# A change to a kernel

A Trainium2 kernel in raw Bass. Each change is traced through the code before it is run; then its result is given, and at the end why.

## The inputs

The reference program's inputs, by name, type and shape:

~~~text
x: float32 [8, 128, 512]
itok_B_1_7: int32 [8]
itok_Bx16_0_63: int32 [8, 16]
itok_B_207_1644: int32 [8]
L0_cond_weight: float32 [512, 512]
L0_cond_bias: float32 [512]
L0_cond_lora_a_weights: float32 [8, 16, 512]
L0_cond_lora_b_weights: float32 [8, 512, 16]
L0_cond_scaling_factors: float32 [8]
L0_attn_w_qkv: float32 [768, 512]
L0_attn_b_qkv: float32 [768]
L0_attn_w_dense: float32 [512, 512]
L0_attn_b_dense: float32 [512]
L0_cond2_Wq: float32 [4096, 512]
L0_cond2_Wk: float32 [1024, 512]
L0_cond2_Wv: float32 [1024, 512]
L0_cond2_Wo: float32 [512, 4096]
L0_cond2_q_norm_w: float32 [128]
L0_cond2_k_norm_w: float32 [128]
L0_cond2_k_cache: float32 [64, 32, 8, 128]
L0_cond2_v_cache: float32 [64, 32, 8, 128]
L0_ffn_W: float32 [512, 512]
L0_ffn_b: float32 [512]
L0_ffn_A: float32 [64, 512]
L0_ffn_B: float32 [512, 64]
L0_ffn_gate_w: float32 [4, 512]
L0_ffn_gate_b: float32 [4]
~~~

## The kernel

This version passes the check below. Parts that the changes do not touch are left out, as marked.

~~~python
from contextlib import ExitStack
import numpy as np
import concourse.bass as bass
from concourse import mybir
ALU = mybir.AluOpType
ACT = mybir.ActivationFunctionType
AX = mybir.AxisListType
F32 = mybir.dt.float32
F32R = mybir.dt.float32r
BF16 = mybir.dt.bfloat16
I32 = mybir.dt.int32
P = 128
B, S, D = 8, 128, 512
KT = D // P
H1, G1, D1 = 32, 8, 16
R1 = 16
C1 = 8
QKV1 = (H1 + 2 * G1) * D1
G, REP, HD = 8, 4, 128
PAGES, PSIZE, NPP = 64, 32, 16
L = PSIZE * NPP
LT = L // P
NT = LT + 1
# ... lines 24 to 29 stand in the diff
MAXR, NR = 64, 4
W3 = D + NR + MAXR
def wait(eng, sem, value):
    if isinstance(value, int) and value <= 0:
        return
    eng.wait_ge(sem, value)
def hold(eng):
    eng.nop(nofuse=True)
def wide(ap, n):
# ... lines 39 to 45 stand in the diff
        ps = ctx.enter_context(nc.psum_tensor("a_ps", [P, 8, 512], F32))
        SC, PT, CTX, M0, M1, M2 = (0, 1), (2, 3), 4, 5, 6, 7
        NQK = H1 + G1
        wc = sb("wc", [P, KT, D])
        wq = sb("wq", [P, KT, QKV1])
        wd = sb("wd", [P, KT, D])
        b_cond = sb("b_cond", [P, KT])
        b_qkv = sb("b_qkv", [P, QKV1])
        b_dense = sb("b_dense", [P, D])
        cos = sb("cos", [P, D1])
        sin = sb("sin", [P, D1])
# ... lines 57 to 63 stand in the diff
        xt = sb("xt", [P, KT, P])
        xin = sb("xin", [P, D])
        low = sb("low", [R1, P])
        yt = sb("yt", [P, KT, P])
        qkv = sb("qkv", [P, QKV1])
        rope_a = sb("rope_a", [P, NQK, D1])
# ... lines 70 to 76 stand in the diff
        mx = sb("mx", [P, H1])
# ... lines 78 to 92 stand in the diff
        qt_ps, kt_ps, qt_sb, bd_sb = sem("qt_ps"), sem("kt_ps"), sem("qt_sb"), sem("bd_sb")
# ... lines 94 to 109 stand in the diff
        rest = ((blocks, "blocks"), (causal, "causal"), (wd, "wd"), (b_dense, "b_dense"))
        load_tables, table_angles, table_products, table_sines = tables(nc, ctx, t, consts)
        @block.sync
        def _(sp):
            sp.dma_start(adapters[:], t["adapters"]).then_inc(ids_in, 16)
            sp.dma_start(pages[:], t["pages"]).then_inc(ids_in, 16)
            def load(b):
                wait(sp, yt_ps, b)
                wait(sp, low_sb, b)
                sp.dma_start(xt[:], t["xt"][:, :, bass.ds(b, 1), :].rearrange("p k b s -> p k (b s)")).then_inc(xt_in, 16)
                a = sp.value_load(adapters[0:1, bass.ds(b, 1)], min_val=0, max_val=7)
                sp.dma_start(la[:], t["la"][bass.ds(a, 1)].rearrange("a (k p) r -> p (a k) r", p=P)).then_inc(xt_in, 16)
                sp.dma_start(lb[:], t["lb"][bass.ds(a, 1)].rearrange("a r o -> (a r) o")).then_inc(xt_in, 16)
                sp.dma_start(ls[:], t["ls"][bass.ds(a, 1)].rearrange("a r o -> (a r) o")).then_inc(xt_in, 16)
            def load_in(b):
                wait(sp, xb_sb, b)
                sp.dma_start(xin[:], t["x"][bass.ds(b, 1)].rearrange("b s d -> (b s) d")).then_inc(xin_in, 16)
# ... lines 127 to 137 stand in the diff
                for dst, name in part:
                    sp.dma_start(dst[:], t[name]).then_inc(signal, 16)
# ... lines 140 to 154 stand in the diff
            def low_rank(a):
                pe.wait_ge(xt_in, 64 * (a + 1))
                wait(pe, xl_sb, a - 2)
                for k in range(KT):
# ... lines 159 to 164 stand in the diff
                    for k in range(KT):
                        pe.matmul(ps[:, M1, o * P:(o + 1) * P], wc[:, k, o * P:(o + 1) * P], xt[:, k],
# ... lines 167 to 178 stand in the diff
            def turn(a):
                pe.wait_ge(rope_done, a + 1)
                for k in range(KT):
                    mm = pe.transpose(ps[:, M1, k * P:(k + 1) * P], qr[:, k * P:(k + 1) * P], ident[:])
                mm.then_inc(qt_ps, 1)
                flat = kr[:].rearrange("p g j d -> p (g j d)")
                for k in range(KT):
                    mm = pe.transpose(ps[:, M2, k * P:(k + 1) * P], flat[:, k * P:(k + 1) * P], ident[:])
                mm.then_inc(kt_ps, 1)
            def scores(b, c):
                if c == 0:
                    pe.wait_ge(qt_sb, b + 1)
                if c % 2 == 0:
                    pe.wait_ge(bd_sb, KT * b + c // 2 + 1)
                wait(pe, masked, 8 * b + c - 1)
# ... lines 194 to 223 stand in the diff
                    mm = pe.matmul(ps[:, M0, :], cxt[:, k], wd[:, k], start=k == 0, stop=k == KT - 1)
                mm.then_inc(de_ps, 1)
            def turn_x1(d):
                pe.wait_ge(x1_sb, d + 1)
                for k in range(KT):
# ... lines 229 to 286 stand in the diff
                act.wait_ge(low_ps, a + 1)
# ... lines 288 to 295 stand in the diff
            def qt_out(a):
                act.wait_ge(qt_ps, a + 1)
                wait(act, sc_ps, 8 * a)
# ... lines 299 to 363 stand in the diff
                dve.tensor_tensor(qr[:], rope_a[:, 0:H1].rearrange("p h d -> p (h d)"),
                                  rope_b[:, 0:H1].rearrange("p h d -> p (h d)"), ALU.add)
                shape = [P, G1, 4, D1]
# ... lines 367 to 372 stand in the diff
                    dve.tensor_tensor(bd[:, k], over(ps[:, M2, k * P:(k + 1) * P], 8), wide(blocks[:], P), ALU.mult).then_inc(bd_sb, 1)
            def mask(b, c):
                dve.wait_ge(sc_ps, 8 * b + c + 1)
                wait(dve, exp_done, 8 * b + c - 1)
                hold(dve)
                for j in range(4):
                    h = 4 * c + j
                    op = dve.tensor_tensor_reduce(sm[:, c % 2, j], ps[:, SC[c % 2], j * P:(j + 1) * P], causal[:], 1.0, MASKED,
                                                  ALU.add, ALU.max, mx[:, h:h + 1])
                op.then_inc(masked, 1)
                dve.wait_ge(masked, 8 * b + c + 1)
# ... lines 384 to 456 stand in the diff
                pool.tensor_tensor(rope_a[:], qk, over(cos[:], NQK), ALU.mult)
# ... lines 458 to 481 stand in the diff
    sem = lambda n: ctx.enter_context(nc.semaphore("t_" + n))
    lens = sb("lens", [P, B], I32)
    lenf = sb("lenf", [P, B])
    key_row = sb("key_row", [P, NT * P])
    token = sb("token", [P, 1])
    inv = sb("inv", [P, HD // 2])
    norms = sb("norms", [P, 2, HD])
# ... lines 489 to 495 left out
    loaded, step, sines = sem("loaded"), sem("step"), sem("sines")
# ... lines 497 to 530 left out
    def table_sines(act):
        act.wait_ge(step, 9)
        act.activation(sine[:], angle[:], ACT.Sin).then_inc(sines, 1)
        act.activation(half_sine[:], angle[:], ACT.Sin, scale=0.5).then_inc(sines, 1)
    return load_tables, table_angles, table_products, table_sines
def phase2_consts(nc, ctx):
    sb = lambda n, s, d: ctx.enter_context(nc.sbuf_tensor(n, s, d))
    return (sb("mask_row", [P, B, NT * P], BF16),
            sb("cw", [P, B, 2, HD], F32), sb("sw", [P, B, 2, HD], F32))
class Item:
# ... lines 541 to 544 left out
        return Item(self.g, self.b + k)
    def before(self):
        if isinstance(self.n, int) and self.n == 0:
            return None
# ... lines 549 to 555 stand in the diff
        sem = lambda n: ctx.enter_context(nc.semaphore("b_" + n))
        ps = ctx.enter_context(nc.psum_tensor("b_ps", [P, 8, 512], F32))
        SC, PT, OT, SM, PJQ, PJK = 0, 2, 4, 5, 6, 7
        NK = NT * P
        CUT = NK // 2
        LEAD = 512 - CUT
        half = sb("half", [P, REP + 1])
        wo_h, wo_l = sb("wo_h", [P, REP, D], F32R), sb("wo_l", [P, REP, D], F32R)
        ck = sb("ck", [P, L])
# ... lines 565 to 574 left out
        sm = sb("sm", [P, 2, NK])
        pf = sb("pf", [P, 2, NK])
        mx, nb = sb("mx", [P, 2, REP]), sb("nb", [P, 2, REP])
        rs, ri = sb("rs", [P, 2, REP]), sb("ri", [P, 2, REP])
        p_h, p_l = sb("p_h", [P, NT, REP * P], F32R), sb("p_l", [P, NT, REP * P], F32R)
        o_h, o_l = sb("o_h", [P, REP * P], F32R), sb("o_l", [P, REP * P], F32R)
        const_sb = sem("const_sb")
        ck_in, cv_in = sem("ck_in"), sem("cv_in")
        wqh_sb, wql_sb, wkvh_sb, wkvl_sb = sem("wqh_sb"), sem("wql_sb"), sem("wkvh_sb"), sem("wkvl_sb")
        woh_sb, wol_sb = sem("woh_sb"), sem("wol_sb")
        k_ps, q_ps, qt_ps, kn_ps = sem("k_ps"), sem("q_ps"), sem("qt_ps"), sem("kn_ps")
        sc_ps, pt_ps, pv_ps, wo_ps = sem("sc_ps"), sem("pt_ps"), sem("pv_ps"), sem("wo_ps")
        qsq_sb, ksq_sb, vnh_sb, vnl_sb = sem("qsq_sb"), sem("ksq_sb"), sem("vnh_sb"), sem("vnl_sb")
        ms_sb, rstd_sb = sem("ms_sb"), sem("rstd_sb")
        qab_sb, qr_sb, kab_sb, kab2_sb, kr_sb = sem("qab_sb"), sem("qr_sb"), sem("kab_sb"), sem("kab2_sb"), sem("kr_sb")
        qth_sb, qtl_sb, kch_sb, kcl_sb = sem("qth_sb"), sem("qtl_sb"), sem("kch_sb"), sem("kcl_sb")
        knh_sb, knl_sb, vch_sb, vcl_sb = sem("knh_sb"), sem("knl_sb"), sem("vch_sb"), sem("vcl_sb")
        mx_sb, nb_sb, exp_sb, ri_sb, pn_sb = sem("mx_sb"), sem("nb_sb"), sem("exp_sb"), sem("ri_sb"), sem("pn_sb")
        ph_sb, pl_sb = sem("ph_sb"), sem("pl_sb")
        oh_sb, ol_sb, h_sb = sem("oh_sb"), sem("ol_sb"), sem("h_sb")
# ... lines 595 to 597 left out
        def slots(eng, slot):
# ... lines 599 to 601 left out
            def head(g):
                for b in range(B):
                    m = Item(g, b)
                    one, two = m.ahead(1), m.ahead(2)
# ... lines 606 to 617 left out
        def _(sp):
            def chunk(g, c):
                if c < KT:
                    wait(sp, wol_sb, KT * (g - 1) + c + 1)
                else:
                    wait(sp, wql_sb, KT * (g + 1))
                    wait(sp, wkvl_sb, g + 1)
                if isinstance(g, int) and g == G:
                    src = t["w3"][c:c + 1]
                else:
                    src = t["w2"][bass.ds(g, 1), c] if c < KT else t["wo2"][bass.ds(g, 1), c - KT]
# ... lines 629 to 643 stand in the diff
                if m and m.b == 7 and one:
                    for c in range(KT, 2 * KT):
                        chunk(m.g + 1, c)
                if not m and one:
                    for c in range(KT, 2 * KT):
                        chunk(0, c)
            slots(sp, slot)
        @block.tensor
        def _(pe):
# ... lines 653 to 656 left out
            def project(m, bank, cols, done):
                for k in range(KT):
                    if m.b == 0 and done is q_ps:
                        pe.wait_ge(wql_sb, KT * m.g + k + 1)
                    mm = three(ps[:, bank, 0:cols.stop - cols.start], (x1t_h[:, m.b, k], x1t_l[:, m.b, k]),
                               (w_h[:, k, cols], w_l[:, k, cols]), k == 0, k == KT - 1)
                mm.then_inc(done, 1)
            def project_q(m):
                wait(pe, qtl_sb, m.n)
                project(m, PJQ, slice(0, REP * HD), q_ps)
            def project_kv(m):
                wait(pe, knl_sb, m.n)
                if m.b == 0:
                    pe.wait_ge(wkvl_sb, m.g + 1)
                project(m, PJK, slice(REP * HD, QKV2), k_ps)
            def turn_q(m):
                pe.wait_ge(qr_sb, m.n + 1)
                for h in range(REP):
                    mm = pe.transpose(ps[:, PJQ, h * P:(h + 1) * P], ra[:, h], ident[:])
                mm.then_inc(qt_ps, 1)
            def turn_new(m):
                pe.wait_ge(kr_sb, m.n + 1)
                pe.transpose(ps[:, PJK, 0:P], ka[:], ident[:]).then_inc(kn_ps, 1)
            def scores(m, h):
# ... lines 681 to 687 left out
                for bank, place, keys in ((SC, slice(LEAD, 512), slice(0, CUT)), (SC + 1, slice(0, CUT), slice(CUT, NK))):
                    mm = three(ps[:, bank, place], (qt_h[:, k, q], qt_l[:, k, q]), (kt_h[:, k, keys], kt_l[:, k, keys]))
                mm.then_inc(sc_ps, 1)
            def turn_probs(m, h):
                pe.wait_ge(pn_sb, REP * m.n + h + 1)
                wait(pe, pl_sb, REP * m.n + h)
                for i in range(NT):
                    mm = pe.transpose(turned_row[:, i], pf[:, h % 2, i * P:(i + 1) * P], ident[:])
                mm.then_inc(pt_ps, 1)
# ... lines 697 to 799 left out
            def exponent(m, h):
                act.wait_ge(nb_sb, REP * m.n + h + 1)
                wait(act, pt_ps, REP * m.n + h - 1)
                act.activation(pf[:, h % 2], sm[:, h % 2], ACT.Exp, bias=nb[:, m.b % 2, h:h + 1],
                               scale=rstd[:, m.b % 4, h:h + 1], accum_out=rs[:, m.b % 2, h:h + 1]).then_inc(exp_sb, 1)
# ... lines 805 to 890 left out
            def invert(m, h):
                dve.wait_ge(exp_sb, REP * m.n + h + 1)
                k = m.b % 2
                dve.reciprocal(ri[:, k, h:h + 1], rs[:, k, h:h + 1]).then_inc(ri_sb, 1)
                dve.wait_ge(ri_sb, REP * m.n + h + 1)
                hold(dve)
                dve.tensor_scalar(pf[:, h % 2], pf[:, h % 2], ri[:, k, h:h + 1], None, ALU.mult).then_inc(pn_sb, 1)
# ... lines 898 to 1011 left out
def phase3(nc, t, ident, w_h, w_l, hacc, x1_dram, out):
    with ExitStack() as ctx:
        sb = lambda n, s, d=F32: ctx.enter_context(nc.sbuf_tensor("c_" + n, s, d))
        sem = lambda n: ctx.enter_context(nc.semaphore("c_" + n))
        ps = ctx.enter_context(nc.psum_tensor("c_ps", [P, 8, 512], F32))
        HT, F, GL, LO = (0, 1), (2, 3), (4, 5), (6, 7)
# ... lines 1018 to 1023 left out
        x1 = sb("x1", [P, B, D])
# ... lines 1025 to 1036 left out
        lowt_ps, lowt_sb, xb_sb, y_sb = sem("lowt_ps"), sem("lowt_sb"), sem("xb_sb"), sem("y_sb")
# ... lines 1038 to 1053 left out
            def turn(b):
                wait(pe, htl_sb, b - 1)
                for i in range(KT):
                    mm = pe.transpose(ps[:, HT[b % 2], i * P:(i + 1) * P], hacc[:, b, i * P:(i + 1) * P], ident[:])
                mm.then_inc(ht_ps, 1)
# ... lines 1059 to 1072 left out
            def low_rank(b):
                k = b % 2
                pe.wait_ge(low_sb, b + 1)
                wait(pe, lowt_sb, b - 1)
                pe.transpose(ps[0:MAXR, LO[k], 0:P], low[:, k], ident[:]).then_inc(lowt_ps, 1)
# ... lines 1078 to 1094 left out
        def _(act):
# ... lines 1096 to 1101 left out
            for b in range(B):
                act.wait_ge(lowt_ps, b + 1)
                act.activation(lowt[:, b % 2], ps[0:MAXR, LO[b % 2], 0:P], ACT.Copy).then_inc(lowt_sb, 1)
# ... lines 1105 to 1107 left out
        def _(dve):
# ... lines 1109 to 1113 left out
            for b in range(B):
                k = b % 2
                dve.wait_ge(gl_ps, b + 1)
                dve.tensor_tensor(sc[:, k], ps[:, GL[k], 0:NR], b_gate[:], ALU.add).then_inc(sc_sb, 1)
# ... lines 1118 to 1120 left out
                dve.scalar_tensor_tensor(out=weight[:, k], in0=sc[:, k], scalar=top[:, k:k + 1], in1=first[:],
                                         op0=ALU.is_ge, op1=ALU.mult).then_inc(weight_sb, 1)
# ... lines 1123 to 1126 left out
                dve.scalar_tensor_tensor(out=low[:, k], in0=most[:], scalar=expert[:, k:k + 1], in1=ps[:, GL[k], NR:NX],
                                         op0=ALU.is_ge, op1=ALU.mult).then_inc(low_sb, 1)
# ... lines 1129 to 1131 left out
                dve.wait_ge(xb_sb, b + 1)
                wait(dve, stored[k], 16 * (b // 2))
                dve.tensor_tensor(y[:, k], ps[:, F[k], :], x1[:, b], ALU.add).then_inc(y_sb, 1)
        @block.gpsimd
        def _(pool):
            pool.wait_ge(weights_in, 16 * len(weights))
            pool.wait_ge(x1_in, 16)
            for b in range(B):
                pool.tensor_tensor(x1[:, b], x1[:, b], b_ffn[:], ALU.add).then_inc(xb_sb, 1)
def build_program(nc, t, out):
    x1_dram = nc.dram_tensor("x1", [B, S, D], F32).ap()
    kv_dram = nc.dram_tensor("kv_of_batch", [B, G, NPP, 2 * HD * PSIZE], F32).ap()
    with ExitStack() as ctx:
# ... lines 1145 to 1161 stand in the diff
    arange = lambda n: np.arange(n, dtype=np.float32)
    t = {}
    t["x"] = f(i["x"])
    t["xt"] = f(i["x"].reshape(B, S, KT, P).transpose(3, 2, 0, 1))
    rows = lambda w: f(w.T.reshape(KT, P, w.shape[0]).transpose(1, 0, 2))
    t["wc"] = rows(i["L0_cond_weight"])
# ... lines 1168 to 1170 left out
    t["ls"] = f(np.broadcast_to(i["L0_cond_scaling_factors"].reshape(8, 1, 1), (8, R1, 1)))
    t["adapters"] = f(i["itok_B_1_7"].reshape(1, B))
    t["pages"] = f(i["itok_Bx16_0_63"].reshape(1, B * NPP))
    def by_kind(w):
        w = w.reshape(G1, 6, D1, *w.shape[1:])
        return np.concatenate([w[:, 0:4].reshape(H1 * D1, *w.shape[3:]), w[:, 4].reshape(G1 * D1, *w.shape[3:]),
# ... lines 1177 to 1183 stand in the diff
    t["sin"] = f(np.concatenate([-np.sin(freqs), np.sin(freqs)], 1).astype(np.float32))
    t["causal"] = np.where(np.tri(S, dtype=bool), np.float32(0), np.float32(MASKED))
    t["blocks"] = np.kron(np.eye(8, dtype=np.float32), np.ones((D1, 1), np.float32))
    t["ident"] = np.eye(P, dtype=np.float32)
    heads = lambda w, n: w.reshape(G, n * HD, D)
    w2 = np.concatenate([heads(i["L0_cond2_Wq"], REP), heads(i["L0_cond2_Wk"], 1), heads(i["L0_cond2_Wv"], 1)], 1)
# ... lines 1190 to 1204 left out
    turned = i["L0_cond2_k_cache"].transpose(0, 2, 3, 1).reshape(PAGES, G, HD * PSIZE)
    values = i["L0_cond2_v_cache"].transpose(0, 2, 1, 3).reshape(PAGES, G, PSIZE * HD)
# ... lines 1207 to 1219 left out
~~~

## The check

Each version is built for the chip and then run in the instruction-level simulator with its race detector on. The run must end, and the outputs must be finite and agree with the reference within bounds. A version can fail by a data race, a semaphore race, a deadlock, NaN or inf, wrong values, a read of memory that it has not written, or a refusal by the build. The simulator fills memory that was never written with NaN and refuses most reads of bytes that still belong to an earlier tile.

## Change 1, to the kernel above

~~~diff
--- before.py
+++ after.py
@@ -24,6 +24,7 @@
 QKV2 = (REP + 2) * HD
 SCALE2 = 1.0 / float(np.sqrt(HD))
 EPS = 1e-6
+EARLY = 6
 MASKED = -1e30
 TWO_PI = (6.28125, 0.0019350051879882812, 3.019916050e-07)
 RANKS = (8, 16, 32, 64)
@@ -39,7 +40,10 @@
     return ap.unsqueeze(2).broadcast_to([ap.shape[0], ap.shape[1], n])
 def over(ap, n):
     return ap.unsqueeze(1).broadcast_to([ap.shape[0], n, ap.shape[1]])
-def phase1(nc, t, x1t_h, x1t_l, ident, consts, raw, raw_in, x1_dram, kv_dram):
+def gather(sp, t, pages, kv_dram, gathered, n):
+    page = sp.value_load(pages[0:1, n:n + 1], min_val=0, max_val=PAGES - 1)
+    sp.dma_start(kv_dram[n // NPP, :, n % NPP], t["kv"][bass.ds(page, 1)].rearrange("a g n -> (a g) n")).then_inc(gathered, 16)
+def phase1(nc, t, x1t_h, x1t_l, ident, consts, raw, raw_in, x1_dram, kv_dram, pages, gathered):
     with ExitStack() as ctx:
         sb = lambda n, s, d=F32: ctx.enter_context(nc.sbuf_tensor("a_" + n, s, d))
         sem = lambda n: ctx.enter_context(nc.semaphore("a_" + n))
@@ -57,7 +61,6 @@
         causal = sb("causal", [P, P])
         blocks = sb("blocks", [P, 8])
         adapters = sb("adapters", [1, B], I32)
-        pages = sb("pages", [1, B * NPP], I32)
         la = sb("la", [P, KT, R1])
         lb = sb("lb", [R1, D])
         ls = sb("ls", [R1, 1])
@@ -70,7 +73,7 @@
         rope_b = sb("rope_b", [P, NQK, D1])
         qr = sb("qr", [P, D])
         kr = sb("kr", [P, G1, 4, D1])
-        v = sb("v", [P, G1, D1])
+        vz = sb("vz", [P, G1, 2, D1])
         qt = sb("qt", [P, KT, P])
         bd = sb("bd", [P, KT, 8, P])
         sm = sb("sm", [P, 2, 4, P])
@@ -78,15 +81,13 @@
         nb = sb("nb", [P, H1])
         rs = sb("rs", [P, H1])
         ri = sb("ri", [P, H1])
-        pr = sb("pr", [P, 2, 4, P])
-        pt = sb("pt", [P, 2, 4, P])
-        cx = sb("cx", [P, D])
+        pr = sb("pr", [P, 4, 4, P])
+        pt = sb("pt", [P, 8, 4, P])
         cxt = sb("cxt", [P, KT, P])
-        xb = sb("xb", [P, D])
+        xb = sb("xb", [P, 2, D])
         x1 = sb("x1", [P, D])
         cond_in, qkv_in, rest_in, ids_in = sem("cond_in"), sem("qkv_in"), sem("rest_in"), sem("ids_in")
         xt_in, xin_in = sem("xt_in"), sem("xin_in")
-        gathered = sem("gathered")
         low_ps, low_sb, yt_ps, yt_sb = sem("low_ps"), sem("low_sb"), sem("yt_ps"), sem("yt_sb")
         q_ps, kv_ps, qkv_sb = sem("q_ps"), sem("kv_ps"), sem("qkv_sb")
         rope_ab, rope_done, v_sb = sem("rope_ab"), sem("rope_done"), sem("v_sb")
@@ -94,16 +95,14 @@
         sc_ps, masked, bias_sb, exp_done = sem("sc_ps"), sem("masked"), sem("bias_sb"), sem("exp_done")
         pt_ps, pv_done = sem("pt_ps"), sem("pv_done")
         pt_sb = [sem("pt_sb_dve"), sem("pt_sb_act")]
-        ri_sb, cx_sb, cxt_ps, cxt_sb = sem("ri_sb"), sem("cx_sb"), sem("cxt_ps"), sem("cxt_sb")
+        ri_sb, pn_sb, cxt_sb, zero_sb = sem("ri_sb"), sem("pn_sb"), sem("cxt_sb"), sem("zero_sb")
         de_ps, xb_sb, x1_sb, x1_out = sem("de_ps"), sem("xb_sb"), sem("x1_sb"), sem("x1_out")
         xt_ps, xh_sb, xl_sb = sem("xt_ps"), sem("xh_sb"), sem("xl_sb")
-        def slots(eng, slot):
-            for b in range(B):
+        def slots(slot):
+            for b in range(-2, B + 1):
                 slot(b)
-        def has_next(b):
-            return not (isinstance(b, int) and b == B - 1)
-        def has_last(b):
-            return not (isinstance(b, int) and b == 0)
+        def inside(b):
+            return 0 <= b < B
         block = ctx.enter_context(nc.Block())
         cond_weights = ((wc, "wc"), (b_cond, "b_cond"))
         qkv_weights = ((wq, "wq"), (b_qkv, "b_qkv"), (cos, "cos"), (sin, "sin"), (ident, "ident"))
@@ -127,11 +126,6 @@
             def store(b):
                 sp.wait_ge(x1_sb, b + 1)
                 sp.dma_start(x1_dram[bass.ds(b, 1)].rearrange("b s d -> (b s) d"), x1[:]).then_inc(x1_out, 16)
-            def gather(b):
-                for j in range(NPP):
-                    page = sp.value_load(pages[0:1, bass.ds(b * NPP + j, 1)], min_val=0, max_val=PAGES - 1)
-                    sp.dma_start(kv_dram[bass.ds(b, 1), :, j].rearrange("b g n -> (b g) n"),
-                                 t["kv"][bass.ds(page, 1)].rearrange("a g n -> (a g) n")).then_inc(gathered, 16)
             sp.wait_ge(ids_in, 32)
             load(0)
             for part, signal in ((cond_weights, cond_in), (qkv_weights, qkv_in), (rest, rest_in)):
@@ -140,15 +134,18 @@
             for c in range(KT):
                 sp.dma_start(raw[:, c], t["w2"][0, c]).then_inc(raw_in[c], 16)
             def slot(b):
-                if has_next(b):
-                    load(b + 1)
-                load_in(b)
-                gather(b)
-                if has_last(b):
-                    store(b - 1)
-            slots(sp, slot)
+                if inside(b - 2):
+                    store(b - 2)
+                if inside(b):
+                    load_in(b)
+                if inside(b + 2) and b > -2:
+                    load(b + 2)
+                if inside(b):
+                    for n in range(b * 2 * EARLY, (b + 1) * 2 * EARLY):
+                        gather(sp, t, pages, kv_dram, gathered, n)
+            slots(slot)
             store(B - 1)
-            sp.wait_ge(gathered, 16 * B * NPP)
+            sp.wait_ge(gathered, 16 * EARLY * NPP)
             sp.wait_ge(x1_out, 16 * B)
         @block.tensor
         def _(pe):
@@ -159,6 +156,8 @@
                     mm = pe.matmul(ps[0:R1, M0, 0:P], la[:, k], xt[:, k], start=k == 0, stop=k == KT - 1)
                 mm.then_inc(low_ps, 1)
             def cond(a):
+                if a == 0:
+                    pe.wait_ge(cond_in, 16 * len(cond_weights))
                 pe.wait_ge(low_sb, a + 1)
                 wait(pe, qt_sb, a)
                 for o in range(KT):
@@ -167,12 +166,16 @@
                                   start=k == 0, stop=False)
                     mm = pe.matmul(ps[:, M1, o * P:(o + 1) * P], lb[:, o * P:(o + 1) * P], low[:], start=False, stop=True)
                 mm.then_inc(yt_ps, 1)
-            def project(a):
+            def project_q(a):
                 pe.wait_ge(yt_sb, a + 1)
-                wait(pe, cxt_sb, a - 1)
+                wait(pe, bd_sb, KT * a)
                 for k in range(KT):
                     mm = pe.matmul(ps[:, M2, :], yt[:, k], wq[:, k, 0:D], start=k == 0, stop=k == KT - 1)
                 mm.then_inc(q_ps, 1)
+            def project_kv(a):
+                if a == 0:
+                    pe.wait_ge(qkv_in, 16 * len(qkv_weights))
+                pe.wait_ge(yt_sb, a + 1)
                 for k in range(KT):
                     mm = pe.matmul(ps[:, M1, 0:QKV1 - D], yt[:, k], wq[:, k, D:], start=k == 0, stop=k == KT - 1)
                 mm.then_inc(kv_ps, 1)
@@ -194,30 +197,28 @@
                 pe.matmul(ps[:, SC[c % 2], :], qt[:, c // 2], bd[:, c // 2, 4 * (c % 2):4 * (c % 2) + 4].rearrange("p j s -> p (j s)"),
                           start=True, stop=True).then_inc(sc_ps, 1)
             def turn_probs(b, c):
-                pe.wait_ge(exp_done, 8 * b + c + 1)
+                pe.wait_ge(pn_sb, 8 * b + c + 1)
                 n = 4 * b + c // 2
                 wait(pe, pt_sb[c % 2], n)
                 for j in range(4):
-                    mm = pe.transpose(ps[:, PT[c % 2], j * P:(j + 1) * P], pr[:, c % 2, j], ident[:])
+                    mm = pe.transpose(ps[:, PT[c % 2], j * P:(j + 1) * P], pr[:, c % 4, j], ident[:])
                 mm.then_inc(pt_ps, 1)
-            def context(b, c):
-                if c == 0:
-                    wait(pe, cx_sb, b)
+            def context(b, half):
+                if half == 0:
+                    wait(pe, cxt_sb, b)
                     pe.wait_ge(v_sb, b + 1)
-                pe.wait_ge(pt_sb[c % 2], 4 * b + c // 2 + 1)
-                for j in range(4):
-                    h = 4 * c + j
-                    mm = pe.matmul(ps[:, CTX, h * D1:(h + 1) * D1], pt[:, c % 2, j], v[:, c], start=True, stop=True)
+                for odd in range(2):
+                    pe.wait_ge(pt_sb[odd], 4 * b + 2 * (half + 1))
+                for k in range(4):
+                    c = 4 * half + k
+                    mm = pe.matmul(ps[32 * k:32 * k + 32, CTX, :], vz[:, c].rearrange("p t d -> p (t d)"),
+                                   pt[:, c].rearrange("p j s -> p (j s)"), start=half == 0, stop=half == 1)
                 mm.then_inc(pv_done, 1)
-            def turn_context(d):
-                pe.wait_ge(cx_sb, d + 1)
-                wait(pe, bd_sb, KT * (d + 2 if has_next(d) else d + 1))
-                for k in range(KT):
-                    mm = pe.transpose(ps[:, M2, k * P:(k + 1) * P], cx[:, k * P:(k + 1) * P], ident[:])
-                mm.then_inc(cxt_ps, 1)
             def dense(d):
+                if d == 0:
+                    pe.wait_ge(rest_in, 16 * len(rest))
                 pe.wait_ge(cxt_sb, d + 1)
-                if has_next(d + 1) and has_next(d):
+                if inside(d + 2):
                     pe.wait_ge(low_sb, d + 3)
                 wait(pe, xl_sb, d)
                 for k in range(KT):
@@ -229,58 +230,49 @@
                     mm = pe.transpose(ps[:, M0, k * P:(k + 1) * P], x1[:, k * P:(k + 1) * P], ident[:])
                 mm.then_inc(xt_ps, 1)
             def slot(b):
-                nxt, last = has_next(b), has_last(b)
-                scores(b, 0)
-                if last:
-                    context(b - 1, 7)
-                if nxt:
-                    low_rank(b + 1)
-                scores(b, 1)
-                if nxt:
+                if inside(b + 1):
                     cond(b + 1)
-                if last:
-                    turn_context(b - 1)
-                turn_probs(b, 0)
-                scores(b, 2)
-                turn_probs(b, 1)
-                scores(b, 3)
-                if last:
+                if inside(b):
+                    scores(b, 2)
+                    scores(b, 3)
+                if inside(b - 1):
+                    turn_probs(b - 1, 6)
+                    turn_probs(b - 1, 7)
+                if inside(b):
+                    scores(b, 4)
+                if inside(b + 1):
+                    project_kv(b + 1)
+                if inside(b - 1):
+                    context(b - 1, 1)
+                if inside(b):
+                    turn_probs(b, 0)
+                if inside(b + 1):
+                    project_q(b + 1)
+                if inside(b):
+                    turn_probs(b, 1)
+                    scores(b, 5)
+                    turn_probs(b, 2)
+                if inside(b - 1):
                     dense(b - 1)
-                context(b, 0)
-                turn_probs(b, 2)
-                context(b, 1)
-                scores(b, 4)
-                if nxt:
-                    project(b + 1)
-                turn_probs(b, 3)
-                context(b, 2)
-                scores(b, 5)
-                turn_probs(b, 4)
-                context(b, 3)
-                if last:
+                if inside(b):
+                    turn_probs(b, 3)
+                    scores(b, 6)
+                    scores(b, 7)
+                    turn_probs(b, 4)
+                if inside(b - 1):
                     turn_x1(b - 1)
-                scores(b, 6)
-                turn_probs(b, 5)
-                context(b, 4)
-                scores(b, 7)
-                if nxt:
+                if inside(b + 1):
                     turn(b + 1)
-                turn_probs(b, 6)
-                context(b, 5)
-                context(b, 6)
-                turn_probs(b, 7)
-            low_rank(0)
-            pe.wait_ge(cond_in, 16 * len(cond_weights))
-            cond(0)
-            pe.wait_ge(qkv_in, 16 * len(qkv_weights))
-            project(0)
-            turn(0)
-            pe.wait_ge(rest_in, 16 * len(rest))
-            slots(pe, slot)
-            context(B - 1, 7)
-            turn_context(B - 1)
-            dense(B - 1)
-            turn_x1(B - 1)
+                if inside(b):
+                    context(b, 0)
+                if inside(b + 2):
+                    low_rank(b + 2)
+                if inside(b):
+                    turn_probs(b, 5)
+                if inside(b + 1):
+                    scores(b + 1, 0)
+                    scores(b + 1, 1)
+            slots(slot)
         @block.scalar
         def _(act):
             def low_out(a):
@@ -288,8 +280,11 @@
                 wait(act, yt_ps, a)
                 act.activation(low[:], ps[0:R1, M0, 0:P], ACT.Copy, scale=ls[:, 0:1]).then_inc(low_sb, 1)
             def y_out(a):
+                if a == 0:
+                    act.wait_ge(cond_in, 16 * len(cond_weights))
                 act.wait_ge(yt_ps, a + 1)
                 wait(act, kv_ps, a)
+                wait(act, q_ps, a)
                 for o in range(KT):
                     op = act.activation(yt[:, o], ps[:, M1, o * P:(o + 1) * P], ACT.Identity, bias=b_cond[:, o:o + 1])
                 op.then_inc(yt_sb, 1)
@@ -299,65 +294,70 @@
                 act.activation(qt[:].rearrange("p k s -> p (k s)"), ps[:, M1, :], ACT.Copy).then_inc(qt_sb, 1)
             def exponent(b, c):
                 act.wait_ge(bias_sb, 8 * b + c + 1)
-                wait(act, pt_ps, 8 * b + c - 1)
+                wait(act, pt_ps, 8 * b + c - 3)
                 for j in range(4):
                     h = 4 * c + j
-                    op = act.activation(pr[:, c % 2, j], sm[:, c % 2, j], ACT.Exp, bias=nb[:, h:h + 1],
+                    op = act.activation(pr[:, c % 4, j], sm[:, c % 2, j], ACT.Exp, bias=nb[:, h:h + 1],
                                         scale=1.0 / D1, accum_out=rs[:, h:h + 1])
                 op.then_inc(exp_done, 1)
             def probs_out(b, c):
                 act.wait_ge(pt_ps, 8 * b + c + 1)
-                wait(act, pv_done, 8 * b + c - 1)
-                act.activation(pt[:, c % 2].rearrange("p j s -> p (j s)"), ps[:, PT[c % 2], :], ACT.Copy).then_inc(pt_sb[1], 1)
+                wait(act, pv_done, 2 * b + c // 4 - 1)
+                act.activation(pt[:, c].rearrange("p j s -> p (j s)"), ps[:, PT[c % 2], :], ACT.Copy).then_inc(pt_sb[1], 1)
             def context_out(d):
-                act.wait_ge(cxt_ps, d + 1)
+                act.wait_ge(pv_done, 2 * (d + 1))
                 wait(act, de_ps, d)
-                act.activation(cxt[:].rearrange("p k s -> p (k s)"), ps[:, M2, :], ACT.Copy).then_inc(cxt_sb, 1)
+                act.activation(cxt[:].rearrange("p k s -> p (k s)"), ps[:, CTX, :], ACT.Copy).then_inc(cxt_sb, 1)
             def x1_high(d):
                 act.wait_ge(xt_ps, d + 1)
                 act.activation(x1t_h[:, bass.ds(d, 1)].rearrange("p b k s -> p (b k s)"), ps[:, M0, :], ACT.Copy).then_inc(xh_sb, 1)
             def slot(b):
-                nxt, last = has_next(b), has_last(b)
-                if nxt:
-                    low_out(b + 1)
-                exponent(b, 0)
-                exponent(b, 1)
-                if nxt:
+                if inside(b - 1):
+                    probs_out(b - 1, 5)
+                if inside(b):
+                    exponent(b, 0)
+                    exponent(b, 1)
+                if inside(b + 1):
                     y_out(b + 1)
-                if last:
+                if inside(b - 1):
+                    probs_out(b - 1, 7)
+                if inside(b):
+                    exponent(b, 2)
+                    exponent(b, 3)
+                    exponent(b, 4)
+                if inside(b - 1):
                     context_out(b - 1)
-                exponent(b, 2)
-                probs_out(b, 1)
-                exponent(b, 3)
-                exponent(b, 4)
-                probs_out(b, 3)
-                exponent(b, 5)
-                if last:
+                if inside(b):
+                    exponent(b, 5)
+                    probs_out(b, 1)
+                    probs_out(b, 3)
+                if inside(b - 1):
                     x1_high(b - 1)
-                exponent(b, 6)
-                probs_out(b, 5)
-                if nxt:
+                if inside(b):
+                    exponent(b, 6)
+                if b == -1:
+                    table_sines(act)
+                if inside(b + 1):
                     qt_out(b + 1)
-                exponent(b, 7)
-                probs_out(b, 7)
+                if inside(b):
+                    exponent(b, 7)
+                if inside(b + 2):
+                    low_out(b + 2)
             load_tables(act)
-            low_out(0)
-            act.wait_ge(cond_in, 16 * len(cond_weights))
-            y_out(0)
-            table_sines(act)
-            qt_out(0)
-            slots(act, slot)
-            context_out(B - 1)
-            x1_high(B - 1)
+            slots(slot)
         @block.vector
         def _(dve):
-            def qkv_out(a):
+            def kv_out(a):
+                if a == 0:
+                    dve.wait_ge(qkv_in, 16 * len(qkv_weights))
+                dve.wait_ge(kv_ps, a + 1)
+                wait(dve, rope_ab, a)
+                wait(dve, v_sb, a)
+                dve.tensor_tensor(qkv[:, D:], ps[:, M1, 0:QKV1 - D], b_qkv[:, D:], ALU.add).then_inc(qkv_sb, 1)
+            def q_out(a):
                 dve.wait_ge(q_ps, a + 1)
                 wait(dve, rope_ab, a)
-                wait(dve, v_sb, a)
-                dve.tensor_tensor(qkv[:, 0:D], ps[:, M2, :], b_qkv[:, 0:D], ALU.add)
-                dve.wait_ge(kv_ps, a + 1)
-                dve.tensor_tensor(qkv[:, D:], ps[:, M1, 0:QKV1 - D], b_qkv[:, D:], ALU.add).then_inc(qkv_sb, 1)
+                dve.tensor_tensor(qkv[:, 0:D], ps[:, M2, :], b_qkv[:, 0:D], ALU.add).then_inc(qkv_sb, 1)
             def rope_sum(a):
                 dve.wait_ge(rope_ab, a + 1)
                 wait(dve, kt_ps, a)
@@ -367,6 +367,8 @@
                 dve.tensor_tensor(kr[:], rope_a[:, H1:].unsqueeze(2).broadcast_to(shape),
                                   rope_b[:, H1:].unsqueeze(2).broadcast_to(shape), ALU.add).then_inc(rope_done, 1)
             def keys_out(a, parts):
+                if a == 0:
+                    dve.wait_ge(rest_in, 16 * len(rest))
                 dve.wait_ge(kt_ps, a + 1)
                 wait(dve, sc_ps, 8 * a)
                 for k in parts:
@@ -384,73 +386,69 @@
                 dve.tensor_scalar(nb[:, 4 * c:4 * c + 4], mx[:, 4 * c:4 * c + 4], -1.0 / D1, None, ALU.mult).then_inc(bias_sb, 1)
             def probs_out(b, c):
                 dve.wait_ge(pt_ps, 8 * b + c + 1)
-                wait(dve, pv_done, 8 * b + c - 1)
-                dve.tensor_copy(pt[:, c % 2].rearrange("p j s -> p (j s)"), ps[:, PT[c % 2], :]).then_inc(pt_sb[0], 1)
-            def invert(b):
-                dve.wait_ge(exp_done, 8 * (b + 1))
-                wait(dve, cx_sb, b)
-                dve.reciprocal(ri[:], rs[:]).then_inc(ri_sb, 1)
-            def normalize(b):
-                dve.wait_ge(ri_sb, b + 1)
-                dve.wait_ge(pv_done, 8 * (b + 1))
-                wait(dve, cxt_ps, b)
-                dve.tensor_tensor(cx[:].rearrange("p (h d) -> p h d", d=D1), ps[:, CTX, :].rearrange("p (h d) -> p h d", d=D1),
-                                  wide(ri[:], D1), ALU.mult).then_inc(cx_sb, 1)
+                wait(dve, pv_done, 2 * b + c // 4 - 1)
+                dve.tensor_copy(pt[:, c].rearrange("p j s -> p (j s)"), ps[:, PT[c % 2], :]).then_inc(pt_sb[0], 1)
+            def invert(b, c):
+                dve.wait_ge(exp_done, 8 * b + c + 1)
+                heads = slice(4 * c, 4 * c + 4)
+                dve.reciprocal(ri[:, heads], rs[:, heads]).then_inc(ri_sb, 1)
             def residual(d):
                 dve.wait_ge(de_ps, d + 1)
                 dve.wait_ge(xb_sb, d + 1)
                 wait(dve, xt_ps, d)
                 wait(dve, x1_out, 16 * d)
-                dve.tensor_tensor(x1[:], ps[:, M0, :], xb[:], ALU.add).then_inc(x1_sb, 1)
+                dve.tensor_tensor(x1[:], ps[:, M0, :], xb[:, d % 2], ALU.add).then_inc(x1_sb, 1)
             def x1_rest(d):
                 dve.wait_ge(xh_sb, d + 1)
                 dve.tensor_tensor(x1t_l[:, bass.ds(d, 1)].rearrange("p b k s -> p (b k s)"), ps[:, M0, :],
                                   x1t_h[:, bass.ds(d, 1)].rearrange("p b k s -> p (b k s)"), ALU.subtract).then_inc(xl_sb, 1)
             def slot(b):
-                nxt, last = has_next(b), has_last(b)
-                mask(b, 0)
-                if last:
-                    normalize(b - 1)
-                mask(b, 1)
-                probs_out(b, 0)
-                mask(b, 2)
-                mask(b, 3)
-                if last:
+                if inside(b):
+                    probs_out(b, 0)
+                if inside(b + 1):
+                    kv_out(b + 1)
+                    q_out(b + 1)
+                if inside(b):
+                    invert(b, 4)
+                    mask(b, 5)
+                    probs_out(b, 2)
+                    invert(b, 5)
+                if inside(b + 1):
+                    rope_sum(b + 1)
+                if inside(b - 1):
                     residual(b - 1)
-                probs_out(b, 2)
-                mask(b, 4)
-                if not last:
+                if inside(b):
+                    mask(b, 6)
+                    mask(b, 7)
+                if b == 0:
                     table_products(dve)
-                if nxt:
-                    qkv_out(b + 1)
-                mask(b, 5)
-                probs_out(b, 4)
-                mask(b, 6)
-                if nxt:
-                    rope_sum(b + 1)
-                mask(b, 7)
-                if nxt:
-                    keys_out(b + 1, range(1))
-                probs_out(b, 6)
-                if nxt:
-                    keys_out(b + 1, range(1, KT))
-                if last:
+                if inside(b - 1):
                     x1_rest(b - 1)
-                invert(b)
+                if inside(b + 1):
+                    keys_out(b + 1, range(KT))
+                    mask(b + 1, 0)
+                if inside(b):
+                    probs_out(b, 4)
+                    invert(b, 6)
+                    invert(b, 7)
+                if inside(b + 1):
+                    mask(b + 1, 1)
+                    mask(b + 1, 2)
+                    invert(b + 1, 0)
+                    mask(b + 1, 3)
+                if inside(b):
+                    probs_out(b, 6)
+                if inside(b + 1):
+                    invert(b + 1, 1)
+                    mask(b + 1, 4)
+                    invert(b + 1, 2)
+                    invert(b + 1, 3)
             table_angles(dve)
-            dve.wait_ge(qkv_in, 16 * len(qkv_weights))
-            qkv_out(0)
-            rope_sum(0)
-            dve.wait_ge(rest_in, 16 * len(rest))
-            keys_out(0, range(KT))
-            slots(dve, slot)
-            normalize(B - 1)
-            residual(B - 1)
-            x1_rest(B - 1)
+            slots(slot)
         @block.gpsimd
         def _(pool):
             def rope(a):
-                pool.wait_ge(qkv_sb, a + 1)
+                pool.wait_ge(qkv_sb, 2 * (a + 1))
                 wait(pool, rope_done, a)
                 qk = qkv[:, 0:NQK * D1].rearrange("p (h d) -> p h d", d=D1)
                 half = D1 // 2
@@ -458,24 +456,41 @@
                 pool.tensor_tensor(rope_b[:, :, 0:half], qk[:, :, half:], over(sin[:, 0:half], NQK), ALU.mult)
                 pool.tensor_tensor(rope_b[:, :, half:], qk[:, :, 0:half], over(sin[:, half:], NQK), ALU.mult).then_inc(rope_ab, 1)
             def values(a):
-                pool.wait_ge(qkv_sb, a + 1)
-                wait(pool, pv_done, 8 * a)
-                hold(pool)
-                pool.tensor_copy(v[:].rearrange("p g d -> p (g d)"), qkv[:, NQK * D1:]).then_inc(v_sb, 1)
+                pool.wait_ge(qkv_sb, 2 * (a + 1))
+                wait(pool, pv_done, 2 * a)
+                half = G1 // 2
+                rows = qkv[:, NQK * D1:].rearrange("p (g d) -> p g d", d=D1)
+                for k in range(2):
+                    op = pool.tensor_copy(vz[:, k * half:(k + 1) * half, k], rows[:, k * half:(k + 1) * half])
+                op.then_inc(v_sb, 1)
+            def normalize(b, c):
+                pool.wait_ge(ri_sb, 8 * b + c + 1)
+                pool.tensor_tensor(pr[:, c % 4], pr[:, c % 4], wide(ri[:, 4 * c:4 * c + 4], P), ALU.mult).then_inc(pn_sb, 1)
             def with_bias(b):
+                if b == 0:
+                    pool.wait_ge(rest_in, 16 * len(rest))
                 pool.wait_ge(xin_in, 16 * (b + 1))
-                wait(pool, x1_sb, b)
-                pool.tensor_tensor(xb[:], xin[:], b_dense[:], ALU.add).then_inc(xb_sb, 1)
+                wait(pool, x1_sb, b - 1)
+                pool.tensor_tensor(xb[:, b % 2], xin[:], b_dense[:], ALU.add).then_inc(xb_sb, 1)
             def slot(b):
-                with_bias(b)
-                if has_next(b):
+                if inside(b + 1):
                     rope(b + 1)
+                if inside(b):
+                    for c in range(4, 8):
+                        normalize(b, c)
+                if inside(b + 1):
+                    normalize(b + 1, 0)
+                    normalize(b + 1, 1)
+                if inside(b):
+                    with_bias(b)
+                if inside(b + 1):
                     values(b + 1)
+                    normalize(b + 1, 2)
+                    normalize(b + 1, 3)
+            pool.memset(vz[:], 0.0).then_inc(zero_sb, 1)
+            pool.wait_ge(zero_sb, 1)
             pool.wait_ge(qkv_in, 16 * len(qkv_weights))
-            rope(0)
-            values(0)
-            pool.wait_ge(rest_in, 16 * len(rest))
-            slots(pool, slot)
+            slots(slot)
 def tables(nc, ctx, t, consts):
     mask_row, cw, sw = consts
     sb = lambda n, s, d=F32: ctx.enter_context(nc.sbuf_tensor("t_" + n, s, d))
@@ -549,7 +564,7 @@
         return Item(self.g, self.b - 1) if self.b else Item(self.g - 1, B - 1)
     def exists(self):
         return not (isinstance(self.g, int) and self.g >= G)
-def phase2(nc, t, x1t_h, x1t_l, ident, consts, raw, raw_in, w_h, w_l, hacc, kv_dram):
+def phase2(nc, t, x1t_h, x1t_l, ident, consts, raw, raw_in, w_h, w_l, hacc, kv_dram, pages, gathered):
     mask_row, cw, sw = consts
     with ExitStack() as ctx:
         sb = lambda n, s, d=F32: ctx.enter_context(nc.sbuf_tensor("b_" + n, s, d))
@@ -629,15 +644,21 @@
                 sp.dma_start(raw[:, c % KT, 0:src.shape[-1]], src.rearrange("g p n -> (g p) n")).then_inc(raw_in[c % KT], 16)
             def rows(m):
                 wait(sp, kcl_sb, m.n)
-                pages = kv_dram[m.b, m.g, :, 0:HD * PSIZE].rearrange("j (d s) -> d j s", d=HD)
-                sp.dma_start(ck[:].rearrange("p (j s) -> p j s", s=PSIZE), pages).then_inc(ck_in, 16)
+                keys = kv_dram[m.b, m.g, :, 0:HD * PSIZE].rearrange("j (d s) -> d j s", d=HD)
+                sp.dma_start(ck[:].rearrange("p (j s) -> p j s", s=PSIZE), keys).then_inc(ck_in, 16)
                 wait(sp, vcl_sb, m.n)
                 for q in range(LT):
                     rows_of = kv_dram[m.b, m.g, :, HD * PSIZE:].rearrange("(t q) (s d) -> q s t d", q=LT, d=HD)[q]
                     sp.dma_start(cv[q * PSIZE:(q + 1) * PSIZE], rows_of).then_inc(cv_in, 16)
             def slot(m, one, two, last):
+                if two and two.g == 0 and two.b == EARLY:
+                    sp.wait_ge(gathered, 16 * NPP * B)
                 if two:
                     rows(two)
+                if two and two.g == 0 and two.b < 4:
+                    count = (B - EARLY) * NPP // 4
+                    for n in range(EARLY * NPP + two.b * count, EARLY * NPP + (two.b + 1) * count):
+                        gather(sp, t, pages, kv_dram, gathered, n)
                 if m and m.b == 3:
                     for c in range(KT):
                         chunk(m.g + 1, c)
@@ -1145,17 +1166,19 @@
         sb = lambda n, s, d=F32: ctx.enter_context(nc.sbuf_tensor(n, s, d))
         ident = sb("ident", [P, P])
         raw = sb("raw", [P, KT, QKV2])
+        pages = sb("pages", [1, B * NPP], I32)
+        gathered = ctx.enter_context(nc.semaphore("gathered"))
         raw_in = [ctx.enter_context(nc.semaphore(f"raw_in{c}")) for c in range(KT)]
         with ExitStack() as inner:
             sb2 = lambda n, s, d: inner.enter_context(nc.sbuf_tensor(n, s, d))
             x1t_h = sb2("x1t_h", [P, B, KT, P], F32R)
             x1t_l = sb2("x1t_l", [P, B, KT, P], F32R)
             consts = phase2_consts(nc, inner)
-            phase1(nc, t, x1t_h, x1t_l, ident, consts, raw, raw_in, x1_dram, kv_dram)
+            phase1(nc, t, x1t_h, x1t_l, ident, consts, raw, raw_in, x1_dram, kv_dram, pages, gathered)
             hacc = sb2("hacc", [P, B, D], F32)
             w_h = sb2("w_h", [P, KT, QKV2], F32R)
             w_l = sb2("w_l", [P, KT, QKV2], F32R)
-            phase2(nc, t, x1t_h, x1t_l, ident, consts, raw, raw_in, w_h, w_l, hacc, kv_dram)
+            phase2(nc, t, x1t_h, x1t_l, ident, consts, raw, raw_in, w_h, w_l, hacc, kv_dram, pages, gathered)
             phase3(nc, t, ident, w_h, w_l, hacc, x1_dram, out)
 def host_arrays(**i):
     f = lambda a: np.ascontiguousarray(a)
@@ -1177,7 +1200,8 @@
                                w[:, 5].reshape(G1 * D1, *w.shape[3:])])
     t["wq"] = rows(by_kind(i["L0_attn_w_qkv"]))
     t["b_qkv"] = f(np.broadcast_to(by_kind(i["L0_attn_b_qkv"]), (P, QKV1)))
-    t["wd"] = rows(i["L0_attn_w_dense"])
+    turned = i["L0_attn_w_dense"].T.reshape(2, 4, 4, D1, D)
+    t["wd"] = f(turned.transpose(1, 0, 3, 2, 4).reshape(P, 4, D))
     t["b_dense"] = f(np.broadcast_to(i["L0_attn_b_dense"], (P, D)))
     freqs = np.outer(arange(S), np.float32(1.0) / np.float32(1000000.0) ** (np.arange(0, D1, 2, dtype=np.float32) / np.float32(D1)))
     t["cos"] = f(np.concatenate([np.cos(freqs), np.cos(freqs)], 1).astype(np.float32))
~~~

### Trace

1. Hunks in order.
 - `EARLY = 6` and a shared `gather(...)` on `pages`, `kv_dram` and `gathered`; `pages` and `gathered` become outer objects.
 - `v` becomes `vz` [P,8,2,16]; `pr` grows to 4 slots, `pt` to 8, `xb` to 2; `cx` goes.
 - Semaphores: `cx_sb`, `cxt_ps` out; `pn_sb`, `zero_sb` in.
 - `slots` runs b = -2..8 with `inside`.
 - SP: order of store/load_in/load, 12 gathers per batch.
 - PE: `project` is split, `context` becomes 4 column-tiled matmuls per half, `turn_context` goes, slots are reordered.
 - ACT, DVE, Pool: reordered; normalization moves to Pool on `pr`.
 - Phase 2: late gathers and a wait. Host: `wd` rows permuted.

2. Gather counts. Phase 1: b=0 gives n=0..11, b=7 gives 84..95, so 96 = EARLY*NPP, and SP waits for 1536. Phase 2: count = 2*16/4 = 8; two.b = 0..3 gives 96..127. At two.b = 6 the wait is 2048 = 16*128. Batches 0..5 were waited for in phase 1, 6 and 7 by this wait before `rows(two)`. `pages` is filled under `ids_in` 32 and now lives in the outer stack. The phase 2 driver's lines are left out; with `two` running (0,0),(0,1),... this closes. Whether `two.g` is always a plain int is not visible; `kv_dram[m.b, m.g, ...]` fits one.

3. Space. Phase 1: the outer set is ident 512, raw 12288, pages 512, x1t 32768, consts 26624 = 72704 bytes. The `a_` buffers add to about 112600. That is 185300 of about 212,800 before the tables, partly unseen. The margin is 27 KB. Phase 2 grows by 512 bytes only; its total cannot be formed.

4. Is the new context layout the one `wd` expects? `ps[32 * k:32 * k + 32, CTX, :]` gets rows t*16+d, columns j*128+s. Group c = 4*half+k has its values at t = half, zeros at the other t, because `values` writes `vz[:, k * half:(k + 1) * half, k]` after the memset, ordered by `zero_sb`. So partition 32k+16t+d, column block j, holds head 4(4t+k)+j = 16t+4k+j. Host: reshape(2,4,4,16,D) is (t,k,j,d,o); transpose(1,0,3,2,4) is (k,t,d,j,o); reshape gives p = 32k+16t+d and block j. `dense` sums `cxt[:, k]` with `wd[:, k]`. They agree.

5. Is the accumulation legal? Half 0 has start=True, half 1 start=False, stop=True. The Trainium skill's PSUM page says the clear covers the bank and the quadrants written, so the four k cannot clear each other; each writes exactly one 32-partition quadrant. Nothing else writes CTX between the halves. The TensorE page allows output starts at 0/32/64/96 with M=32. Half 1 adds a zero block to half 0's rows and the values to rows that half 0 zeroed. Closed.

6. CTX turnover: `context(b,0)` waits `cxt_sb` b, so `context_out(b-1)` has read the bank; that read waits `pv_done` 2(d+1). `cxt` is rewritten only after `de_ps` d. Closed.

7. `pt` slots: `probs_out(b,c)` waits pv_done 2b+c//4-1. For c<4 this is 2b-1, meaning context(b-1,0) is done; for c>=4 it is 2b, context(b-1,1) done. Each half reads just its four slots, after `pt_sb[odd]` 4b+2 or 4b+4. Right.

8. `pr`, `rs`, `ri`: exponent(b,c) waits pt_ps 8b+c-3, so chunk c-4 was transposed and the slot is free. That transpose waited for pn_sb, which waited for ri_sb, so chunk (b-1,c)'s `rs` and `ri` columns were also consumed. Example: exponent(1,0) waits 5 = turn_probs(0,4). `invert(1,0)` waits exp_done 9, hence follows normalize(0,0). The ri_sb order on DVE is (b,4),(b,5),(b,6),(b,7),(b+1,0..3); Pool normalizes in the same order, PE consumes likewise. Closed.

9. `vz`, `qkv`: values(b+1) waits pv_done 2(b+1), all contexts of b. kv_out(a) waits rope_ab a and v_sb a; q_out waits rope_ab a. Pool waits qkv_sb 2(a+1), both halves. `yt` now waits for kv_ps and q_ps. Closed.

10. Banks M0, M1, M2. low_rank(b+2) waits xl_sb b, so x1_rest(b-1) has read M0; dense(b-1) waits low_sb b+2 for low_out(b+1). For d = 6 and 7 that wait is dropped, but cond(7) already waited low_sb 8. For M1: cond waits qt_sb, project_kv waits yt_sb, turn waits rope_done, which implies qkv_sb. For M2: project_q waits bd_sb 4a, turn waits rope_done. No unordered pair.

11. Startup for deadlock. Slot -2: PE low_rank(0), ACT low_out(0). Slot -1: cond(0), y_out(0), project_kv(0), project_q(0), kv_out, q_out, rope(0), rope_sum(0), turn(0). ACT does table_sines, then qt_out(0). SP load(1) needs yt_ps 1 and low_sb 1, so low_rank(1) proceeds; then scores(0,0),(0,1). DVE blocks at mask(0,2) until PE slot 0 gives scores(0,2) after cond(1), whose low_sb 2 comes from low_out(1). First-use weight waits all stand: cond_in in PE and ACT, qkv_in in PE, DVE and Pool, rest_in in keys_out, dense and with_bias.

12. Middle slot b. Does Pool's values(b), ahead of normalize(b,2), block a cycle? It needs context(b-1,1), before which PE does cond(b+1), scores 2 and 3, turn_probs(b-1,6),(b-1,7), scores 4 and project_kv(b+1). Turn 7 needs pt_sb from ACT probs_out(b-1,5), first in the ACT slot. Scores 4 needs mask(b,2), which needs exponent(b,0). Context needs DVE probs_out(b-1,6), after mask(b,3), and ACT probs_out(b-1,7), after y_out(b+1). All are reachable without normalize(b,2).

13. Later in the slot: turn_probs(b,3) needs ACT probs_out(b,1), placed after exponent(b,5), which needs mask(b,5) and so scores(b,5), earlier on PE. context_out(b-1) follows exponent(b,4), whose mask(b,4) needs only exponent(b,2). turn_probs(b,4) needs normalize(b,4) after rope(b+1), with q_out(b+1) before invert(b,4) on DVE. turn_x1(b-1) needs residual(b-1), whose xb_sb comes from Pool slot b-1 ahead of values(b) and whose x1_out 16(b-1) comes from store(b-2), first in SP slot b. low_rank(b+2) needs load(b+2) and x1_rest(b-1), which precedes keys_out on DVE. No cycle.

14. End: slot 7 leaves turn_probs(7,6),(7,7), context(7,1), dense and turn_x1 for slot 8; ACT has probs_out(7,5),(7,7), context_out, x1_high; DVE waits in probs_out(7,6) until then. SP does store(6), then store(7). All counts are met.

15. `xb`: with_bias(b) waits x1_sb b-1, so residual(b-2) has read that slot; xin is reloaded after xb_sb b. Pool's operands in normalize are all SBUF. `values` loses `hold(pool)`; its waits remain and no scalar pointer is read.

16. No fault is established. The riskiest access is the split accumulation in CTX, closed by `start=half == 0` on separate quadrants and `wait(pe, cxt_sb, b)`; next is the slot order, traced without a cycle. Residual doubt: the unseen phase 2 driver, space, tables. Forecast: it passes.

Verdict before the run: it passes the check (chance of passing: 82 in 100).

### Result

The version passed the check. It also gave the right result on a Trainium2 chip.

## Why change 1 passed

A near version failed with a semaphore race:

~~~text
SemaphoreRace: SP (I-5174) waits for semaphore $100 gathered >= 1792, which can be met by SP (I-4678) (incremented it to 1552), SP (I-4692) (incremented it to 1568), SP (I-4706) (incremented it to 1584), SP (I-4720) (incremented it to 1600), SP (I-4734) (incremented it to 1616), SP (I-4748) (incremented it to 1632), SP (I-4762) (incremented it to 1648), SP (I-4776) (incremented it to 1664), SP (I-4798) (incremented it to 1680), SP (I-4812) (incremented it to 1696), SP (I-4826) (incremented it to 1712), SP (I-4840) (incremented it to 1728), SP (I-4854) (incremented it to 1744), SP (I-4868) (incremented it to 1760), SP (I-4882) (incremented it to 1776), SP (I-4896) (incremented it to 1792) and [cut]
~~~

From that version to this one:

~~~diff
--- before.py
+++ after.py
@@ -645,6 +645,6 @@
             def rows(m):
                 wait(sp, kcl_sb, m.n)
-                pages = kv_dram[m.b, m.g, :, 0:HD * PSIZE].rearrange("j (d s) -> d j s", d=HD)
-                sp.dma_start(ck[:].rearrange("p (j s) -> p j s", s=PSIZE), pages).then_inc(ck_in, 16)
+                keys = kv_dram[m.b, m.g, :, 0:HD * PSIZE].rearrange("j (d s) -> d j s", d=HD)
+                sp.dma_start(ck[:].rearrange("p (j s) -> p j s", s=PSIZE), keys).then_inc(ck_in, 16)
                 wait(sp, vcl_sb, m.n)
                 for q in range(LT):
@@ -652,6 +652,6 @@
                     sp.dma_start(cv[q * PSIZE:(q + 1) * PSIZE], rows_of).then_inc(cv_in, 16)
             def slot(m, one, two, last):
-                if two and two.g == 0:
-                    wait(sp, gathered, 16 * NPP * (two.b + 1))
+                if two and two.g == 0 and two.b == EARLY:
+                    sp.wait_ge(gathered, 16 * NPP * B)
                 if two:
                     rows(two)
~~~

The change holds where it could most easily have broken: the late gathers. All 128 page copies signal one semaphore, `gathered`. Phase 1 issues 96 and waits for `16 * EARLY * NPP` = 1536, every increment issued so far. Phase 2 issues 8 more at each of `two.b` 0 to 3, then waits once, at `two.b == EARLY`, for `16 * NPP * B` = 2048. Again that is every increment.

The near version waited for `16 * NPP * (two.b + 1)`, which is 1792 at `two.b` 6, the value in the message. By then all 32 late copies had been issued, enough to reach 2048. The wait could therefore be met while a copy for batch 6 was still in flight and copies for batch 7 had filled the count. The message lists increments from 1552 to 1792 and is then cut; the later ones up to 2048 likely follow. The message reports the race, and the Trainium skill's DMA page gives the rule: DMAs complete in no fixed order, so a partial count on a shared semaphore does not say which data landed, unless the uncounted copies are ordered after the counted ones.

Renaming the local `pages` in `rows` to `keys` is inert, because `gather` is called in `slot`. The near version on a chip: not run.

The trace in hindsight. The forecast was right. Step 2 decided it: its 96, 1536, 8 and 2048 recount, but it never says that a partial count would race, and step 16 ranks the split accumulation in CTX above it. Step 13 has one false phrase, "needs only exponent(b,2)": `mask(b, 4)` also waits `sc_ps` at 8b+5, and `exponent(b, 4)` waits `pt_ps` at 8b+1. Both come from PE work placed before `dense(b - 1)`, so its conclusion stands. Step 2 rests on the left-out phase 2 driver, and step 3 on unseen tables; the pass settles those doubts for the build and the simulator, and the chip run gave the right result.

To carry over. When DMAs that share one semaphore are moved or split across phases, check that each wait asks for the sum of all increments issued by then, except those ordered after the ones it counts, since a smaller count can otherwise be met by a later copy.
